# A change to a kernel

A Trainium2 kernel in raw Bass. Each change is traced through the code before it is run; then its result is given, and at the end why.

## The inputs

The reference program's inputs, by name, type and shape:

~~~text
x: float32 [8, 256, 256]
ctx_2048: float32 [8, 77, 512]
mask_BxS2_ik0: int32 [8, 77]
g_xattn: float32 [2]
g_ffn: float32 [2]
L0_xattn_b: float32 [1]
L0_ffn_gate_w: float32 [64, 256]
L0_ffn_gate_bias: float32 [64]
L0_ffn_Wg: float32 [64, 176, 256]
L0_ffn_Wu: float32 [64, 176, 256]
L0_ffn_Wd: float32 [64, 256, 176]
L0_ffn_Sg: float32 [352, 256]
L0_ffn_Su: float32 [352, 256]
L0_ffn_Sd: float32 [256, 352]
L1_xattn_w_qkv: float32 [768, 256]
L1_xattn_w_proj: float32 [256, 256]
L1_xattn_b_proj: float32 [256]
L1_ffn_norm_w: float32 [256]
L1_ffn_w1: float32 [1024, 256]
L1_ffn_w3: float32 [1024, 256]
L1_ffn_w2: float32 [256, 1024]
L1_ffn_gate_w: float32 [8, 256]
L1_ffn_a1: float32 [8, 16, 256]
L1_ffn_b1: float32 [8, 1024, 16]
L1_ffn_a3: float32 [8, 16, 256]
L1_ffn_b3: float32 [8, 1024, 16]
L1_ffn_a2: float32 [8, 16, 1024]
L1_ffn_b2: float32 [8, 256, 16]
~~~

## The kernel

This version passes the check below. Parts that the changes do not touch are left out, as marked.

~~~python
from contextlib import ExitStack
import concourse.bass as bass
from concourse import mybir
F32 = mybir.dt.float32
F32R = mybir.dt.float32r
BF16 = mybir.dt.bfloat16
FP16 = mybir.dt.float16
I32 = mybir.dt.int32
ALU = mybir.AluOpType
ACT = mybir.ActivationFunctionType
AX = mybir.AxisListType.X
P = 128
BATCH, SEQ, D = 8, 256, 256
T = BATCH * SEQ
NT = T // P
TB = SEQ // P
DC = D // P
# ... lines 18 to 26 left out
HPV = 4
GROUPS = H1 // HPV
# ... lines 29 to 32 left out
NG1 = H1 // HG1
# ... lines 34 to 60 left out
AHEAD = 3
# ... lines 62 to 65 left out
class Chain:
    def __init__(self, eng, sem):
        self.eng, self.sem, self.base, self.k = eng, sem, 0, 0
    def at(self, base):
# ... lines 70 to 78 left out
def after(eng, sem, count):
    if not (isinstance(count, int) and count <= 0):
        eng.wait_ge(sem, count)
def bass_flamingo(nc, A, out):
    with ExitStack() as ctx:
# ... lines 84 to 102 left out
        ident = sb("ident", [P, P])
        triE = sb("triE", [P, E1, E1])
        gates = sb("gates", [P, 4])
        tg = sb("tg", [P, 4])
        nS = sb("nS", [P, 2, D])
# ... lines 108 to 166 left out
        with ExitStack() as region:
# ... lines 168 to 177 left out
            wproj = s("wproj", [P, NG1, D])
# ... lines 179 to 182 left out
            rec = s("rec", [P, TB, HPV])
            recX = s("recX", [P, TB, HPV, P // HPV])
# ... lines 185 to 188 left out
            attN = s("attN", [P, NG1, SEQ])
# ... lines 190 to 268 left out
        ps = ctx.enter_context(nc.psum_tensor("ps", [P, 8, 512], F32))
# ... lines 270 to 272 left out
        dve_own, dve_sub, dve_norms, dve_turn, pool_own, pool_turn = (sem(n) for n in ("dve_own", "dve_sub", "dve_norms", "dve_turn", "pool_own", "pool_turn"))
# ... lines 274 to 306 left out
        d_s, d_mx, d_hl, d_nm, d_nd, d_pt, d_exp, d_pv, d_au, d_den, d_rx, d_att, d_pr, d_x = (
            sem(n) for n in ("d_s", "d_mx", "d_hl", "d_nm", "d_nd", "d_pt", "d_exp", "d_pv", "d_au", "d_den", "d_rx", "d_att", "d_pr", "d_x"))
        e_in, e_st, e_sel = (sem(n) for n in ("e_in", "e_st", "e_sel"))
# ... lines 310 to 322 left out
        def col(ap, t):
            return ap[:, bass.ds(t, 1)]
# ... lines 325 to 347 left out
        def table(eng, row, first, n, low, high):
            _, values = nc.values_load_multi_w_load_instructions(
                row[0:1, bass.ds(first, n)], engines=[eng.engine], min_val=low, max_val=high,
                skip_runtime_bounds_check_because="the tables are clamped to these bounds when they are made")
            return values
        EARLY_B, LATE_B = slice(0, NT - 4), slice(NT - 4, NT)
        EARLY_E, LATE_E = slice(0, NT - 2 * TB), slice(NT - 2 * TB, NT)
        def inside(j):
            return not isinstance(j, int) or 0 <= j < NRUN
        def stores_of(q):
# ... lines 358 to 366 stand in the diff
            n = len(FIRST_BANKS) if isinstance(b, int) and b == 0 else 1
            return FIRST_BANKS[j % n], j - n
        def unit_needs(j):
            return -1 if j < U_K else ROWS_OF[j][0] + U_K if j in ROWS_OF else 0
# ... lines 371 to 379 stand in the diff
        def group(b, gi):
            return GROUPS * b + gi
        def first_of(n):
            return 2 * n - 1
        def second_of(n):
            return 2 * n
# ... lines 386 to 389 left out
        def den_bank(b, gi):
            return HEAD_BANK if last_batch(b) and gi > 1 else (TB * HPV * gi + DEN_AT + AHEAD) % SCORE_BANKS
        def att_read(b, gi):
            return ATT_STEPS * (NG1 * b + gi // 2) + 1 + gi % 2
        def away_done(b, gi):
            return ATT_STEPS * (NG1 * b + gi // 2) + (ATT_STEPS if gi % 2 else 1)
# ... lines 396 to 414 stand in the diff
            b, k = (b - 1, k + STEPS) if k < 0 else (b + 1, k - STEPS) if k >= STEPS else (b, k)
            return None if isinstance(b, int) and not 0 <= b < BATCH else (b, k)
        def group_at(b, k, steps):
            n = at_step(b, k - steps)
            return (n[0], n[1] // (TB * HPV)) if n and n[1] % (TB * HPV) == 0 else None
        def units_at(b, k, later=0):
            for j, steps in enumerate(UNIT_AT):
                if steps[-1] < STEPS and k - later in steps and to_come(b + 1):
                    yield b + 1, j, steps.index(k - later), len(steps)
                if steps[-1] >= STEPS and k - later + STEPS in steps and not (isinstance(b, int) and (b == 0 or k >= STEPS)):
                    yield b, j, steps.index(k - later + STEPS), len(steps)
        def to_come(b):
            return not isinstance(b, int) or b < BATCH
        def last_batch(b):
            return isinstance(b, int) and b + 1 == BATCH
# ... lines 430 to 449 left out
        def _(sp):
# ... lines 451 to 484 left out
            for q in range(WSLOT - 1):
                sp.wait_ge(w_ld[q], 32)
                sp.sem_inc(w_ready, 1)
            sp.wait_ge(b_er, 1)
            with sp.Fori(1, E0 // WSLOT) as i:
                for q in range(WSLOT):
# ... lines 491 to 495 left out
                    sp.sem_inc(w_ready, 1)
            sp.wait_ge(w_ld[WSLOT - 1], 32 * E0 // WSLOT)
            sp.sem_inc(w_ready, 1)
# ... lines 499 to 501 left out
            for kind in range(2):
                for q in range(HPV):
                    rows, h = (2 * q + kind) * DH1, HPV * kind + q
                    sp.dma_start(wproj[rows:rows + DH1], A["wproj"][h * DH1:(h + 1) * DH1]).then_inc(ld_d, 16)
# ... lines 506 to 524 left out
            def load_values(b):
                if b >= 2:
                    sp.wait_ge(d_pv, H1 * (b - 1))
                for g in range(NG1):
                    for kind in range(2):
                        sp.dma_start(v1[0:NKEY, b % 2, 0, g, kind, :, kind, :], A["ctx"][b][:, D:2 * D].rearrange("k (g e q d) -> g e k q d", g=NG1, e=2, q=HPV)[g, kind]).then_inc(d_cv[b % 2], 16)
            def store_nT(b):
                sp.wait_ge(e_in, e_copied(b, TB - 1))
# ... lines 533 to 583 left out
        def _(pool):
# ... lines 585 to 638 left out
            def gather(b):
                need = pool.value_load(exp_row[0:1, b:b + 1], min_val=1, max_val=E0)
                pool.wait_ge(w_ready, need)
                pool.sem_inc(pool_turn, 1)
# ... lines 643 to 645 left out
                pool.indirect_dma_start(out=xg[:, b % XS, :], out_offset=None, in_=n1_rows,
                                        in_offset=bass.IndirectOffsetOnAxis(ap=idx[:, b:b + 1], axis=0)).then_inc(c_g[b % XS], 16)
# ... lines 648 to 665 left out
            def gather_row(b, s, r, k):
                u = TOPK * (TB * b + r) + k
                q = TB * s + r
                pool.indirect_dma_start(out=yg[:, q, k, :], out_offset=None, in_=y_rows,
                                        in_offset=bass.IndirectOffsetOnAxis(ap=slotG[:, u:u + 1], axis=0)).then_inc(k_half if (b, r) == (0, 1) and k < HALF_ROWS else k_ld[q], 16)
# ... lines 671 to 676 left out
            def gather_in_turn(b, n, step):
# ... lines 678 to 680 left out
                pool.wait_ge(d_mx, step + AHEAD)
                pool.sem_inc(pool_turn, 1)
# ... lines 683 to 687 left out
            own.at(own.k)
# ... lines 689 to 694 left out
            def split(k):
# ... lines 696 to 706 left out
                def part(ap, j):
                    return ap[:, j:j + 1, :] if 6 <= k < 10 else ap[:, j * RAW // 2:(j + 1) * RAW // 2]
                own.step(pool.tensor_tensor(part(low, 0), part(raw, 0), part(high, 0).bitcast(F32), ALU.subtract))
                pool.tensor_tensor(part(low, 1), part(raw, 1), part(high, 1).bitcast(F32), ALU.subtract).then_inc(r_done, 1)
            def e_power(b):
                pool.wait_ge(e_in, E_STEPS * b + E_VE)
                tiles = slice(TB * b, TB * (b + 1))
                pool.tensor_tensor(r0[:, tiles], ve[:, tiles], half[:, tiles], ALU.pow).then_inc(e_in, 1)
            def context(b, r):
                pool.wait_ge(d_ctx, 16 * b + 16)
                if not (isinstance(b, int) and b < 2):
                    pool.wait_ge(d_pt, EXPS * (b - 1))
                    pool.sem_inc(pool_turn, 1)
                rows = kM[0:DKEY, r, :, 0:NKEY]
                pool.tensor_copy(rows, kraw[0:DKEY]).then_inc(d_ck, 1)
                pool.wait_ge(d_ck, CK * b + 1)
                pool.tensor_tensor(ktmp[0:DKEY], rows.bitcast(F32), klow[0:DKEY].unsqueeze(2).broadcast_to([DKEY, HP1, NKEY]), ALU.mult).then_inc(d_ck, 1)
                pool.wait_ge(d_ck, CK * b + 2)
                pool.tensor_tensor(rows, kraw[0:DKEY], ktmp[0:DKEY], ALU.subtract).then_inc(d_ck, 1)
            def add_bias(b):
                pool.wait_ge(d_n, TB * b + TB)
# ... lines 728 to 738 stand in the diff
            def sum_rows(b, r):
                t, q = TB * b + r, TB * (b % 2) + r
                pool.wait_ge(k_ld[q], landed(b, r))
                pool.wait_ge(k_red, 2 * t)
                own.step(pool.tensor_tensor(yg[:, q, 0:2, :], yg[:, q, 0:2, :], yg[:, q, 4:6, :], ALU.add))
                own.link(pool.tensor_tensor(yg[:, q, 2:4, :], yg[:, q, 2:4, :], yg[:, q, 6:8, :], ALU.add))
# ... lines 745 to 747 left out
            def long_work(b, quarter):
# ... lines 749 to 753 left out
                if last_batch(b) and quarter == 1:
                    f_rest_nT(0)
                if last_batch(b) and quarter == 2:
                    f_masks(0)
                if last_batch(b) and quarter == 3:
                    f_rest_lT(0)
            def pool_batch(b, s, i):
# ... lines 761 to 771 left out
                for n in range(TB * TOPK):
                    at = GATHER_STEP * n
                    if to_come(b + 3):
                        gather_in_turn(b + 3, n, STEPS * b + at)
                    if at in SUM_AFTER and b and to_come(b + 2):
                        sum_rows(b + 2, SUM_AFTER.index(at))
                    if at == (FIRST_VE_AT if b == 0 else VE_AT) and to_come(b + 2):
                        power_d(b + 7, slice(s, s + 1))
                    if at == E_POW_AT and b:
# ... lines 781 to 788 stand in the diff
                    own.link(pool.memset(triE[:], 1.0))
                    pool.affine_select(out=triE[:], in_=triE[:], compare_op=ALU.is_gt, fill=0.0, base=0,
                                       pattern=[[1, E1], [-1, E1]], channel_multiplier=0).then_inc(const_ready, 1)
            def f_masks(b):
                pool.wait_ge(e_sel, SEL_DONE + SEL_STEPS * (TB * b >= EARLY_E.stop))
                after(pool, f_low, LOW_STEPS * b)
                tiles = slice(TB * b, TB * (b + 1))
                for kind in range(3):
                    pool.tensor_copy(maskS[:, kind, :, :].rearrange("p t (e r) -> p t e r", e=E1),
                                     selE[:, kind, tiles, :].unsqueeze(3).broadcast_to([P, TB, E1, R1]))
                pool.tensor_copy(maskS[:, 3, :, :], rho[:, tiles].unsqueeze(2).broadcast_to([P, TB, ER])).then_inc(f_low, 1)
# ... lines 800 to 814 left out
            pool.wait_ge(d_zero, ZERO_PIECES)
            context(0, 0)
            for n in range(NORM_GATHERS, TB * TOPK):
                gather_row(1, 1, *divmod(n, TOPK))
            pool.wait_ge(d_gate, 1)
            add_bias(0)
# ... lines 821 to 828 stand in the diff
                f_masks(b)
                f_rest_lT(b)
        @block.scalar
        def _(act):
            act.wait_ge(ld_small, 64)
            act.activation(tg[:], gates[:], ACT.Tanh).then_inc(tanh_ready, 1)
            def a_copy_nT(t, r):
                act.wait_ge(a_t, t + 1)
                after(act, a_s, t - 1)
                act.copy(nT[:, r, :, :], ps[:, 0, 0:D].rearrange("p (c n) -> p c n", c=DC)).then_inc(a_nT, 1)
# ... lines 839 to 842 left out
            def a_copy_pT(t):
                act.wait_ge(a_pt, t + 1)
                after(act, a_o, t)
                for c in range(DC):
                    act.copy(pTA[:, c * HC0:(c + 1) * HC0, :],
# ... lines 848 to 860 left out
            def b_copy_nT(t):
                r = t % 2
                act.wait_ge(b_t, t + 1)
                act.copy(turned(t), ps[:, 3 * r, 0:D].rearrange("p (c n) -> p c n", c=DC)).then_inc(b_nT, 1)
# ... lines 865 to 870 left out
            def s_y_out(t, r, i):
                act.wait_ge(c_dn, t + 1)
                after(act, s_add, t - 1)
                act.activation(yC[:, r, :], ps[:, 6, 0:D], ACT.Copy, scale=tg[:, 2:3]).then_inc(s_y, 1)
            def s_copy_hT(t):
                act.wait_ge(s_th, t + 1)
                after(act, c_dn, t)
                act.copy(hT[:], ps[0:IC, 4, :].rearrange("p (f c n) -> p f c n", f=2, c=2)).then_inc(s_hT, 1)
# ... lines 879 to 882 left out
            def s_step(t, r, i, tiles=()):
                first = isinstance(t, int) and t == 0
                for f in range(2):
# ... lines 886 to 888 left out
                    act.copy(us[:, f, :], ps[:, 2 + f, I0:GU]).then_inc(s_u, 1)
# ... lines 890 to 911 left out
            def c_copy_xT(b, n):
# ... lines 913 to 916 left out
                act.copy(xT[:, n % 2, :, :], ps[:, n % 2, 0:D].rearrange("p (c n) -> p c n", c=DC)).then_inc(c_xT, 1)
            def store_y(b, n):
                act.wait_ge(c_y, b + 1)
                act.dma_start(y_rows[bass.ds(b * P, P), :], yC[:, n % YS, :]).then_inc(c_st[n % YS], 16)
# ... lines 921 to 943 left out
            def l_copy_hT(n):
# ... lines 945 to 948 left out
                act.copy(hT[:], ps[0:IC, 5, :].rearrange("p (f c n) -> p f c n", f=2, c=2)).then_inc(l_hT, 1)
# ... lines 950 to 961 left out
            def d_unit(b, r, j):
# ... lines 963 to 965 left out
                if j < U_K:
                    i = act.copy(nTD[:], two)
                elif j == U_K:
                    i = act.copy(kqh[:, 0, :, :], two)
                elif j == U_V:
                    for kind in range(2):
                        i = act.copy(v1[:, r, 1:3, :, kind, :, kind, :].rearrange("p t g q d -> p (t g) q d"),
                                     ps[:, bank, :].rearrange("p (t e q d) -> p t e q d", t=TB * NG1, e=2, q=HPV)[:, :, kind, :, :])
                elif j == U_Q:
                    i = act.activation(kqh[:, 1, :, :], two, ACT.Copy, scale=float(DH1) ** -0.5)
                else:
                    m, p = ROWS_OF[j]
                    if m:
                        for h in range(2):
                            rows = slice(h * (P // 2), (P // 2, DKEY)[h])
                            i = act.copy(qP[rows, p:p + 2, h, :], ps[rows, bank, :].rearrange("p (c n) -> p c n", c=DC))
                    else:
                        i = act.copy(kM[0:DKEY, r, p:p + 2, NKEY:NK1], ps[0:DKEY, bank, :].rearrange("p (c n) -> p c n", c=DC))
                i.then_inc(d_ea, 1)
            def d_land(b, gi):
                act.wait_ge(d_nm, first_of(group(b, gi) + 1))
                after(act, d_nd, 16 * XROWS * group(b, gi))
                act.copy(nmT[:], ps[0:XROWS * HPV, 4, SEQ:2 * SEQ]).then_inc(d_nm, 1)
            def d_move(b, gi):
                act.wait_ge(d_nm, second_of(group(b, gi) + 1))
                for m in range(XROWS):
                    act.dma_start(qP[DKEY + m:DKEY + m + 1, 2 * gi:2 * gi + 2, :, :].rearrange("p a e n -> p (a e) n").bitcast(F32), nmT[m * HPV:(m + 1) * HPV, :]).then_inc(d_nd, 16)
            def d_exps(b, gi, i):
# ... lines 994 to 999 stand in the diff
                act.copy(attU[:], ps[:, 4, 0:SEQ]).then_inc(d_au, 1)
            def f_high_nT(b, r, i):
                act.wait_ge(f_ld[r], 16 * (i + 1))
                after(act, f_h, FC1 * (b - 1))
                act.copy(nTE[0][:, r, :, :], nA[:, r, :, :]).then_inc(f_nT, 1)
            def f_copy_masks(b, r):
                act.wait_ge(f_low, LOW_STEPS * b + LOW_TURNED)
                after(act, f_out, OUT_STEPS * (b - 1))
                act.copy(maskT[:, r, 0:2, :], ps[:, 6, :].rearrange("p (k n) -> p k n", k=2))
                act.copy(maskT[:, r, 2:4, :], ps[:, 7, :].rearrange("p (k n) -> p k n", k=2)).then_inc(f_low, 1)
            def f_high_lT(b, r):
                act.wait_ge(f_low, LOW_STEPS * b + LOW_CHOSEN)
                after(act, f_d, FC1 * (b - 1))
                act.copy(lT[0][:, r, :, :, :], lF).then_inc(f_low, 1)
            def f_copy_half():
                act.wait_ge(f_half, 1)
                act.wait_ge(d_ck, CK * BATCH)
                act.copy(maskT[:, 0, 0:2, :], ps[:, HEAD_BANK, :].rearrange("p (k n) -> p k n", k=2)).then_inc(f_half, 1)
            def f_copy_rest():
                act.wait_ge(f_low, LOW_TURNED)
                act.copy(maskT[:, 0, 2:4, :], ps[:, HEAD_BANK, :].rearrange("p (k n) -> p k n", k=2)).then_inc(f_low, 1)
# ... lines 1021 to 1023 left out
            def f_head(k):
                if k == SELECT_AT[0]:
                    e_exp(EARLY_E, 0)
                if k == HEAD_HIGH_AT:
# ... lines 1028 to 1030 left out
                if k == HEAD_HALF_AT + 1:
                    f_copy_half()
                if k == HEAD_TURN_AT + 1:
                    f_copy_rest()
                if k == HEAD_COPY_AT:
                    act.wait_ge(d_pt, EXPS * (BATCH - 1))
                    f_high_lT(0, 0)
            def d_step(b, r, k):
                if n := group_at(b, k, MOVE_AT):
                    d_move(*n)
                if n := group_at(b, k, LAND_AT):
                    d_land(*n)
                for i, at in enumerate(BANK_AT):
                    if n := group_at(b, k, at):
# ... lines 1045 to 1050 stand in the diff
                    if part == parts - 1:
                        d_unit(u, r if u is b else 1 - r, j)
            def d_batch(b, r, i):
                for k in range(STEPS):
                    d_step(b, r, k)
            for j in range(UNITS):
                d_unit(0, 0, j)
            batches(act, d_batch)
            for k in range(STEPS, STEPS + TAIL):
# ... lines 1060 to 1065 left out
            def f_high_g(b, f):
# ... lines 1067 to 1070 left out
                act.copy(gT[0][:, f % 2, :, :], gg[:, f % 2, :, :]).then_inc(f_gh, 1)
                act.wait_ge(f_gs, n + 1)
                act.copy(gsT[0][:, f % 2, :], gsum[:, f % 2, :]).then_inc(f_gsh, 1)
            def f_batch(b, r, i):
                for f in range(FC1):
                    if f == LATE_EXP_AT and isinstance(b, int) and b == 0:
                        e_exp(LATE_E, 1)
                    if f == PREP_AT + 1 and not last_batch(b):
                        f_copy_masks(b + 1, 1 - r)
                    f_silu(b, f, False)
                    if f == LOW_AT + 1 and not last_batch(b):
# ... lines 1082 to 1085 left out
                    if f == OUT_AT and not last_batch(b):
# ... lines 1087 to 1091 left out
        def _(pe):
            def mm(o, lhsT, rhs, start, stop, **kw):
                return pe.matmul(o, lhsT, rhs, start=start, stop=stop, **kw)
            def transpose_n(bank, r):
                for c in range(DC):
                    last = pe.transpose(ps[:, bank, c * P:(c + 1) * P], nS[:, r, c * P:(c + 1) * P], ident[:])
                return last
            pe.wait_ge(const_ready, 2)
            two_idents = ident[:].unsqueeze(1).broadcast_to([P, 2, P])
            def keep_busy(bank, n):
                for _ in range(n):
                    mm(ps[:, bank, 0:2 * P], ident[:], two_idents, True, True)
# ... lines 1104 to 1341 left out
            def d_unit(b, j, parts=(0, 1)):
                bank, last_unit = unit_bank(b, j)
                after(pe, d_ea, UNITS * b + last_unit + 1)
                if last_unit in RESTS:
                    pe.wait_ge(d_el, len(RESTS) * b + RESTS.index(last_unit) + 1)
                if unit_needs(j) > last_unit:
                    pe.wait_ge(d_ea, UNITS * b + unit_needs(j) + 1)
                if j < U_K:
                    pe.wait_ge(d_n, TB * b + TB)
                    for r in range(TB):
                        for c in range(DC):
                            last = pe.transpose(ps[:, bank, (c * TB + r) * P:(c * TB + r + 1) * P], nS[:, r, c * P:(c + 1) * P], ident[:])
                elif j in (U_K, U_Q):
                    at = D if j == U_K else 0
                    for g in parts:
                        for c in range(DC):
                            last = mm(ps[:, bank, g * SEQ:(g + 1) * SEQ], wqkv[:, c, at + g * P:at + (g + 1) * P], nTD[:, c, :], c == 0, c == DC - 1)
                elif j == U_V:
                    for r in parts:
                        for c in range(DC):
                            last = mm(ps[:, bank, r * D:(r + 1) * D], nTD[:, c, r * P:(r + 1) * P], wqkv[:, c, 2 * D:3 * D], c == 0, c == DC - 1)
                else:
                    m, p0 = ROWS_OF[j]
# ... lines 1365 to 1367 left out
                    for e in range(2):
                        p = p0 + e
                        o = ps[:, bank, e * SEQ:(e + 1) * SEQ]
                        mm(o, place[:, 2 - 2 * m, p % NPAR, :], kqh[:, m, p // NPAR, :], True, False)
                        last = mm(o, place[:, 3 - 2 * m, p % NPAR, :], kql[:, m, p // NPAR, :], False, True)
                if 1 in parts:
                    last.then_inc(d_p, 1)
            def d_scores(b, k, s):
                h, t = k // TB, k % TB
                if k % (TB * HPV) == 0:
# ... lines 1378 to 1380 left out
                after(pe, d_mx, STEPS * b + k - SCORE_BANKS + 1)
                mm(ps[:, k % SCORE_BANKS, 0:NKP], qP[0:DKEY, h // 2, h % 2, t * P:(t + 1) * P], kM[0:DKEY, s, h // 2, :], True, True).then_inc(d_s, 1)
            KEYS_AT = (0, NKEY, NKEY + P)
            def d_turn_max(b, gi):
                pe.wait_ge(d_hl, 2 * group(b, gi) + 2)
                after(pe, d_nm, second_of(group(b, gi)))
                after(pe, d_au, group(b, gi) - 1)
                for t in range(TB):
                    last = pe.transpose(ps[0:XROWS * HPV, 4, SEQ + t * P:SEQ + (t + 1) * P], hl[:, gi % 2, t, :, :].rearrange("p x q -> p (x q)").bitcast(F32), ident[:])
                last.then_inc(d_nm, 1)
            def d_across(b, gi, i, s):
                if i == 0:
                    pe.wait_ge(d_nd, 16 * XROWS * (group(b, gi) + 1))
                after(pe, d_exp, EXPS * b + BANKS * gi + i - 2)
                for half in range(2):
                    h, c = HPV * gi + (2 * i + half) // 3, (2 * i + half) % 3
                    last = mm(ps[:, 5 + i % 3, half * SEQ:(half + 1) * SEQ], kM[:, s, h // 2, KEYS_AT[c]:KEYS_AT[c] + P], qP[:, h // 2, h % 2, :], True, True)
                last.then_inc(d_pt, 1)
            def d_values(b, gi, s, i):
# ... lines 1400 to 1402 left out
                after(pe, d_au, group(b, gi))
                after(pe, d_nm, second_of(min(group(b, gi) + 2, GROUPS * BATCH) if isinstance(b, int) else group(b, gi) + 2))
                for c, rows in enumerate((NKEY, P, P)):
                    for q in range(HPV):
                        last = mm(ps[32 * q:32 * (q + 1), 4, 0:SEQ], v1[0:rows, s, c, gi // 2, gi % 2, q, :, :].rearrange("p a d -> p (a d)"),
                                  pT[0:rows, pT_slot(gi, q // 2), q % 2, c, :], c == 0, c == 2, skip_group_check=True)
                        if c == 2:
                            last.then_inc(d_pv, 1)
            def d_dens(b, gi):
                pe.wait_ge(d_au, group(b, gi) + 1)
                after(pe, d_den, second_of(group(b, gi)))
# ... lines 1414 to 1420 stand in the diff
                last.then_inc(d_den, 1)
            def d_return(b, gi):
                pe.wait_ge(d_rx, first_of(group(b, gi) + 1))
                after(pe, d_att, att_read(b, gi - 1) if gi else ATT_STEPS * NG1 * b)
                after(pe, d_x, TB * b)
                if gi and not (isinstance(b, int) and b == 0):
                    pe.wait_ge(e_in, E_STEPS * b)
# ... lines 1428 to 1448 stand in the diff
                for r in range(TB):
                    for c in range(DC):
                        last = mm(ps[:, bank, at + r * E1:at + (r + 1) * E1], nTs[:, c, r * P:(r + 1) * P], ga13[:, c, 0:E1], c == 0, c == DC - 1)
                last.then_inc(e_in, 1)
            def head_masks(kind):
                for j in range(2):
                    for t in range(TB):
                        at = j * SEQ + t * P
                        last = pe.transpose(ps[:, HEAD_BANK, at:at + P], maskS[:, kind + j, t, :], ident[:])
                return last
            def f_head(k):
                if k == HEAD_HALF_AT:
# ... lines 1461 to 1464 left out
                if k == HEAD_TURN_AT:
                    pe.wait_ge(f_half, 2)
                    head_masks(2).then_inc(f_low, 1)
                if k == HEAD_RANKS_AT:
                    f_ranks(0, 0, HEAD_BANK)
            def f_ranks(b, r, bank):
                pe.wait_ge(f_low, LOW_STEPS * b + LOW_COPIED)
                for m in range(2):
                    for c in range(DC):
                        last = mm(ps[:, bank, m * SEQ:(m + 1) * SEQ], ga13[:, c, E1 + m * ER:E1 + (m + 1) * ER],
                                  nA[:, r, c, :], c == 0, c == DC - 1)
                last.then_inc(f_low, 1)
            def split_products(o, stationary, moving, start, stop, **kw):
                for n, (a, b) in enumerate(((0, 0), (0, 1), (1, 0))):
                    last = mm(o, stationary[a], moving[b], start and n == 0, stop and n == 2, **kw)
                return last
            def f_base(b, r, f, m):
                for c in range(DC):
                    split_products(ps[:, f % 4, m * SEQ:(m + 1) * SEQ], [w[:, m, c, f * P:(f + 1) * P] for w in w13],
                                   [n[:, r, c, :] for n in nTE], m == 0 and c == 0, False, skip_group_check=True)
            def d_step(b, s, i, k):
                if n := group_at(b, k, DEN_AT):
                    d_dens(*n)
                if n := at_step(b, k + AHEAD):
                    d_scores(*n, s if k + AHEAD < STEPS else 1 - s)
                if n := group_at(b, k, TURN_AT):
                    d_turn_max(*n)
                for bank, at in enumerate(BANK_AT):
                    if n := group_at(b, k, at):
                        d_across(*n, bank, s if n[0] is b else 1 - s)
                if n := group_at(b, k, VALUES_AT):
                    d_values(*n, s if n[0] is b else 1 - s, i if n[0] is b or s else i - 1)
# ... lines 1497 to 1509 stand in the diff
                    f_head(k)
            def d_batch(b, s, i):
                for k in range(STEPS):
                    d_step(b, s, i, k)
            pe.wait_ge(d_zero, ZERO_PIECES)
            for j in range(UNITS):
                d_unit(0, j)
            for k in range(AHEAD):
# ... lines 1518 to 1523 left out
                    f_base(0, 0, f, m)
            pe.wait_ge(r_done, 12)
            pe.wait_ge(f_nT, NT_LOW)
            pe.wait_ge(d_mx, STEPS * BATCH)
            for k in range(STEPS, STEPS + TAIL):
# ... lines 1529 to 1541 stand in the diff
            def late_turn():
                pe.wait_ge(e_in, E_STEPS * (BATCH - 1) + E_NORMED[1])
                for r in range(TB):
                    for c in range(DC):
                        last = pe.transpose(ps[:, 6, r * D + c * P:r * D + (c + 1) * P], nS[:, r, c * P:(c + 1) * P], ident[:])
                    last.then_inc(e_in, 1)
            def f_masks(b):
                if isinstance(b, int) and b == 1:
                    pe.wait_ge(e_in, E_STEPS * BATCH)
                pe.wait_ge(f_low, LOW_STEPS * b + LOW_MASKS)
                for kind in range(4):
                    for t in range(TB):
                        at = (kind % 2) * SEQ + t * P
                        last = pe.transpose(ps[:, 6 + kind // 2, at:at + P], maskS[:, kind, t, :], ident[:])
                last.then_inc(f_low, 1)
            def f_low_rank(r, f, m, which):
                return split_products(ps[:, f % 4, m * SEQ:(m + 1) * SEQ], [w[:, m, f * P:(f + 1) * P] for w in b13],
                                      [n[:, r, which, m, :] for n in lT], False, True, skip_group_check=True)
# ... lines 1560 to 1569 left out
            def f_free(b, f):
                if f == 0:
                    pe.wait_ge(f_nT, NT_STEPS * b + NT_LOW)
                if f == 3 and isinstance(b, int) and b == 0:
                    pe.wait_ge(d_x, NT)
# ... lines 1575 to 1580 left out
            def f_down(b, f):
# ... lines 1582 to 1589 left out
                for t in range(TB):
                    last = split_products(ps[:, 4, t * D:(t + 1) * D], [g[:, f % 2, t * P:(t + 1) * P] for g in gsT],
                                          [w[:, f, ER:ER + D] for w in aw2], f == 0 and t == 0, False, skip_group_check=True)
                last.then_inc(f_dn, 1)
            def f_low_out(b):
                pe.wait_ge(f_out, OUT_STEPS * b + OUT_ADDED)
                for t in range(TB):
                    last = mm(ps[:, 4, t * D:(t + 1) * D], um[:, 0, t * P:(t + 1) * P], b2T[:], False, True, skip_group_check=True)
# ... lines 1598 to 1622 left out
        def _(dve):
# ... lines 1624 to 1697 left out
            def a_step(t, r, i):
# ... lines 1699 to 1712 left out
                dve.tensor_tensor(oA[:], o[:, :, 0:DH0], recA[:].unsqueeze(2).broadcast_to([P, H0, DH0]), ALU.mult).then_inc(a_od, 1)
# ... lines 1714 to 1757 left out
            def choose(tiles):
# ... lines 1759 to 1798 left out
                dve.tensor_tensor(rw_, rw_, ssum_.unsqueeze(2).broadcast_to([P, nt, E0]), ALU.mult).then_inc(b_rw, 1)
# ... lines 1800 to 1871 left out
            def c_step(j, i, n):
                dve.wait_ge(c_g[n % XS], 16 * (turn(i, n, XS) + 1))
                after(dve, c_y, j - XS + 1)
                dve.tensor_scalar(wS[:, n % XS:n % XS + 1], xg[:, n % XS, bass.ds(D - 1 + regs["expert"][n], 1)], 0.0, None, ALU.add).then_inc(c_w, 1)
# ... lines 1876 to 1883 left out
            def clear(n):
# ... lines 1885 to 1896 left out
                elif n == 11:
                    dve.tensor_reduce(rec[:], ident[:].rearrange("p (q e d) -> p e q d", q=HPV, e=2), AX, ALU.add).then_inc(d_zero, 1)
                elif n == 12:
                    dve.wait_ge(d_zero, n)
                    dve.tensor_reduce(halves[:], rec[:], AX, ALU.add).then_inc(d_zero, 1)
# ... lines 1902 to 1908 left out
            def e_ve_in(b):
# ... lines 1910 to 1913 left out
                dve.tensor_scalar(ve[:, tiles], rr[:, tiles], LN_EPS * RMS_EPS, None, ALU.add).then_inc(e_in, 1)
# ... lines 1915 to 1917 left out
            def e_norm(b, r):
                dve.wait_ge(d_p, min(UNITS * (b + 2) + 1, UNITS * BATCH))
                after(dve, e_in, E_STEPS * b)
                norm(TB * b + r, r, rr).then_inc(e_in, 1)
            def e_copy(b, r, bank, at):
                dve.wait_ge(e_in, e_turned(b, r))
                after(dve, e_st, 16 * b)
                dve.wait_ge(ld_e, 16 * 5)
                dve.tensor_tensor(nTs[:, :, r * P:(r + 1) * P], ps[:, bank, at:at + D].rearrange("p (c n) -> p c n", c=DC),
                                  nwP[:].unsqueeze(2).broadcast_to([P, DC, P]), ALU.mult).then_inc(e_in, 1)
            def e_take(b, bank, at):
                dve.wait_ge(e_in, E_STEPS * b + E_LOGITS)
                dve.tensor_copy(lg[:, TB * b:TB * (b + 1), :], ps[:, bank, at:at + TB * E1].rearrange("p (t e) -> p t e", t=TB)).then_inc(e_in, 1)
            def select(tiles, phase, gt, eq, part):
# ... lines 1932 to 1938 left out
                if part == 0:
                    dve.wait_ge(e_in, E_STEPS * (tiles.stop // TB))
# ... lines 1941 to 1980 left out
            def d_reduce(b, s, r, part):
# ... lines 1982 to 1985 left out
                cols = slice(part * D // 2, (part + 1) * D // 2)
                dve.tensor_reduce(ysum[:, q, cols], yg[:, q, :, cols].rearrange("p k d -> p d k"), AX, ALU.add).then_inc(k_red, 1)
            def d_sum(b, s, r):
                t = TB * b + r
                sub.at(sum_step(b) + r)
                dve.wait_ge(k_red, 2 * t + 2)
                dve.scalar_tensor_tensor(out=x[:, bass.ds(t, 1), :], in0=ysum[:, TB * s + r, None, :], scalar=tg[:, 2:3],
                                         in1=x[:, bass.ds(t, 1), :], op0=ALU.mult, op1=ALU.add).then_inc(k_used, 1)
                dve.wait_ge(k_used, t + 1)
                sub.step(dve.bn_stats(stD[:, s, r, :], x[:, bass.ds(t, 1), :].rearrange("p t d -> p (t d)")))
            def d_ve(b, s):
                sub.at(sum_step(b) + TB)
# ... lines 1998 to 2002 left out
            def d_rstd(b, s):
                sub.at(sum_step(b) + 2 * TB)
                newton(pow_ready, b + 5, r0D[:, s, :], r1D[:, s, :], veD[:, s, :], rstdD[:, s, :], 1.0, sub)
            def d_norm(b, s):
                for r in range(TB):
                    after(dve, d_p, UNITS * (b - 1) + 1)
                    after(dve, e_in, E_STEPS * (b - 2))
                    dve.tensor_scalar(nS[:, r, None, :], x[:, bass.ds(TB * b + r, 1), :], mvD[:, s, r, 0:1],
                                      rstdD[:, s, r:r + 1], ALU.subtract, ALU.mult).then_inc(d_n, 1)
            def d_rest(b, j):
                dve.wait_ge(d_ea, UNITS * b + j + 1)
                m = int(j == U_Q)
# ... lines 2015 to 2017 left out
            def d_max(b, k):
                gi, q, t = k // TB // HPV, k // TB % HPV, k % TB
                dve.wait_ge(d_s, STEPS * b + k + 1)
                dve.tensor_reduce(nmx[:, gi % 2, t, q:q + 1], ps[:, k % SCORE_BANKS, 0:NK1], AX, ALU.max, negate=True).then_inc(d_mx, 1)
            def d_split_max(b, gi):
                n = group(b, gi)
                dve.wait_ge(d_mx, STEPS * b + TB * HPV * (gi + 1))
# ... lines 2025 to 2028 left out
            def d_recs(b, gi):
                dve.wait_ge(d_den, first_of(group(b, gi) + 1))
                if n := at_step(b, TB * HPV * gi + DEN_AT + AHEAD):
                    dve.wait_ge(d_s, STEPS * n[0] + n[1] + 1)
                after(dve, d_rx, first_of(group(b, gi)) if not isinstance(b, int) or group(b, gi) else 0)
                dve.reciprocal(rec[:].rearrange("p t h -> p (t h)"), ps[:, den_bank(b, gi), NKP:NKP + TB * HPV]).then_inc(d_den, 1)
            def d_att_out(b, gi):
                g, kind = divmod(gi, 2)
                dve.wait_ge(d_rx, second_of(group(b, gi) + 1))
                if kind == 0:
                    after(dve, d_pr, TB * b)
                dve.scalar_tensor_tensor(out=attU[:] if kind else attN[:, g, :], in0=attU[:], scalar=halves[:, kind:kind + 1],
                                         in1=ps[:, 3, 0:SEQ], op0=ALU.mult, op1=ALU.mult).then_inc(d_att, 1)
                if kind:
                    dve.wait_ge(d_att, att_read(b, gi))
                    dve.tensor_tensor(attN[:, g, :], attN[:, g, :], attU[:], ALU.add).then_inc(d_att, 1)
# ... lines 2045 to 2053 stand in the diff
            def second_batch(k):
                if k in SECOND_REDUCE_AT:
                    d_reduce(1, 1, *divmod(SECOND_REDUCE_AT.index(k), 2))
                for r in range(TB):
                    if k == SECOND_SUMS_AT[r]:
                        d_sum(1, 1, r)
# ... lines 2060 to 2063 left out
            def e_step(b, k):
                if k == E_VE_AT:
                    e_ve_in(b)
                if k == E_RSTD_AT:
                    e_rstd(b)
                for r in range(TB):
# ... lines 2070 to 2076 stand in the diff
                dve.wait_ge(f_low, LOW_STEPS * b + LOW_RANKS)
                both = ps[:, bank, :].rearrange("p (m n) -> p m n", m=2)
                for which, kind in enumerate((0, 2)):
                    last = dve.tensor_tensor(lF[:, which, :, :], both, maskT[:, r, kind, None, :].broadcast_to([P, 2, SEQ]), ALU.mult)
                last.then_inc(f_low, 1)
            def d_step(b, k):
                if n := group_at(b, k, DEN_AT):
                    d_recs(*n)
                if n := at_step(b, k + AHEAD):
                    d_max(*n)
                if n := group_at(b, k, SPLIT_AT):
                    d_split_max(*n)
                if n := group_at(b, k, ATT_AT):
                    d_att_out(*n)
            def d_batch(b, r, i):
                for k in range(STEPS):
# ... lines 2093 to 2095 left out
                    if k == (SECOND_NORM_AT if b == 0 else 0) and not last_batch(b):
                        d_norm(b + 1, 1 - r)
                    if to_come(b + 2):
                        reduce_at, sums_at, ve_at = (FIRST_REDUCE_AT, FIRST_SUMS_AT, FIRST_VE_AT) if b == 0 else (REDUCE_AT, SUMS_AT, VE_AT)
                        if k in reduce_at and b == 0:
                            d_reduce(b + 2, r, *divmod(reduce_at.index(k), 2))
                        if k in sums_at:
                            d_sum(b + 2, r, sums_at.index(k))
# ... lines 2104 to 2107 left out
                    for t in range(TB):
                        if k == RES_AT[t] and not (isinstance(b, int) and b == 0):
# ... lines 2110 to 2112 left out
                    if last_batch(b):
                        if k == SELECT_AT[0]:
                            dve.wait_ge(d_p, UNITS * BATCH)
                            dve.wait_ge(d_pt, EXPS * (BATCH - 1))
                        if k in SELECT_AT:
                            select(EARLY_E, 0, gtE, eqE, SELECT_AT.index(k))
                        if k == HEAD_LOW_AT:
                            f_low_in(0, 0, HEAD_BANK)
                    for j in RESTS:
                        if k == UNIT_AT[j][-1] + 2 and not last_batch(b):
                            d_rest(b + 1, j)
            dve.tensor_scalar(bproj[:], bproj[:], tg[:, 1:2], None, ALU.mult).then_inc(d_gate, 1)
# ... lines 2125 to 2127 left out
            def l_sum(n):
                t = NEARLY + n
                dve.wait_ge(l_dn, n + 1)
                dve.scalar_tensor_tensor(out=x[:, t:t + 1, :], in0=ps[:, 6 + n % 2, None, 0:D], scalar=tg[:, 2:3],
# ... lines 2132 to 2150 left out
            def d_first(b):
                for part in range(2):
                    d_reduce(b, b, 0, part)
# ... lines 2154 to 2159 left out
            d_norm(0, 0)
            for j in RESTS:
                d_rest(0, j)
            for k in range(AHEAD):
                d_max(0, k)
            for b in range(BATCH):
# ... lines 2166 to 2171 stand in the diff
            e_rstd(BATCH - 1)
            for r in range(TB):
                e_norm(BATCH - 1, r)
            total[0] += NT
            def f_gated(b, f, second):
                n = chunk(b, f)
# ... lines 2178 to 2201 left out
            def f_result(b):
                dve.wait_ge(f_out, OUT_STEPS * b + OUT_DONE)
                after(dve, o_st, 16 * b)
                for r in range(TB):
                    t = TB * b + r
                    dve.scalar_tensor_tensor(out=yE[:, r, None, :], in0=ps[:, 4, None, r * D:(r + 1) * D], scalar=wE[:, 0, bass.ds(t, 1)],
                                             in1=x[:, bass.ds(t, 1), :], op0=ALU.mult, op1=ALU.add).then_inc(f_y, 1)
            def f_batch(b, r, i):
                for f in range(FC1):
                    if isinstance(b, int) and b == 0:
                        for s in range(TB):
                            if f == LATE_TURN_AT + 1:
                                e_copy(BATCH - 1, s, 6, s * D)
                        if f == LATE_LOGITS_AT + 1:
                            e_take(BATCH - 1, 7, 0)
                        for part in LATE_SELECT_AT.get(f, ()):
                            select(LATE_E, 1, gtL, eqL, part)
                    if f == OUT_AT and not (isinstance(b, int) and b == 0):
                        f_low_mid(b - 1, 1 - r)
                    if f == LOW_AT + 1 and not last_batch(b):
                        f_low_in(b + 1, 1 - r, 6)
# ... lines 2223 to 2244 left out
        for part in range(3):
# ... lines 2246 to 2297 left out
~~~

## The check

Each version is built for the chip and then run in the instruction-level simulator with its race detector on. The run must end, and the outputs must be finite and agree with the reference within bounds. A version can fail by a data race, a semaphore race, a deadlock, NaN or inf, wrong values, a read of memory that it has not written, or a refusal by the build. The simulator fills memory that was never written with NaN and refuses most reads of bytes that still belong to an earlier tile.

## Change 1, to the kernel above

~~~diff
--- before.py
+++ after.py
@@ -358,9 +358,9 @@
             return (NRUN - q + YS - 1) // YS
         STEPS = TB * H1
         CK = 3
-        U_K, U_Q, U_V = 1, 2, 5
-        ROWS_OF = {3: (0, 0), 4: (1, 0), 6: (0, 2), 7: (1, 2), 8: (0, 4), 9: (0, 6), 10: (1, 4), 11: (1, 6)}
-        UNIT_AT = ((11,), (13, 14), (16, 17), (19,), (21,), (23, 24), (26,), (28,), (33,), (35,), (37,), (40,))
+        U_K, U_Q, U_V = 1, 2, 6
+        ROWS_OF = {3: (0, 0), 4: (1, 0), 5: (0, 2), 7: (1, 2), 8: (0, 4), 9: (0, 6), 10: (1, 4), 11: (1, 6)}
+        UNIT_AT = ((12,), (14, 15), (18, 19), (22,), (24,), (26,), (28, 29), (33,), (35,), (37,), (39,), (43,))
         RESTS = (U_K, U_Q)
         FIRST_BANKS = (2, 5, 6)
         def unit_bank(b, j):
@@ -371,9 +371,9 @@
         def rows_units(h0):
             return max(j for j, (_, p) in ROWS_OF.items() if 2 * p <= h0)
         SCORE_BANKS = 2
-        TURN_AT, LAND_AT, MOVE_AT = 6, 7, 8
-        BANK_AT = (10, 11, 12, 14, 15, 16)
-        VALUES_AT, AWAY_AT, DEN_AT, SPREAD_AT, RETURN_AT, ATT_AT = 18, 19, 21, 22, 24, 25
+        TURN_AT, LAND_AT, MOVE_AT = 7, 8, 9
+        BANK_AT = (12, 13, 14, 16, 17, 18)
+        VALUES_AT, AWAY_AT, DEN_AT, SPREAD_AT, RETURN_AT, ATT_AT = 20, 21, 23, 24, 26, 27
         SPLIT_AT = 5
         TAIL = (GROUPS - 1) * TB * HPV + ATT_AT + 1 - STEPS
         ATT_STEPS = 3
@@ -396,19 +396,19 @@
         REDUCE_AT, SUMS_AT, VE_AT, RSTD_AT = (9, 11, 14, 16), (13, 15), 20, 28
         FIRST_REDUCE_AT, FIRST_SUMS_AT, FIRST_VE_AT = (11, 13, 16, 18), (15, 20), 22
         SECOND_REDUCE_AT, SECOND_SUMS_AT, SECOND_VE_AT, SECOND_RSTD_AT, SECOND_NORM_AT = (0, 1, 2, 3), (4, 4), 5, 8, 9
-        PROJ_AT, RES_AT = ((18, 19), (20, 21)), (20, 22)
-        E_VE_AT, E_POW_AT, E_RSTD_AT, E_NORM_AT = 22, 24, 25, (26, 26)
-        E_TURN_AT, E_COPY_AT, E_LOGITS_AT, E_TAKE_AT = (27, 29), (28, 30), 31, 31
+        PROJ_AT, RES_AT = (20, 21), (22, 23)
+        E_VE_AT, E_POW_AT, E_RSTD_AT, E_NORM_AT = 23, 24, 26, (26, 27)
+        E_TURN_AT, E_COPY_AT, E_LOGITS_AT, E_TAKE_AT = 28, (29, 29), 30, 31
         ZERO_PIECES = 13
-        SELECT_AT = tuple(range(10, 21))
-        HEAD_HIGH_AT, HEAD_HALF_AT, HEAD_TURN_AT, HEAD_RANKS_AT, HEAD_LOW_AT, HEAD_COPY_AT = 13, 25, 27, 29, 31, 33
+        SELECT_AT = tuple(range(14, 25))
+        HEAD_HIGH_AT, HEAD_HALF_AT, HEAD_TURN_AT, HEAD_RANKS_AT, HEAD_LOW_AT, HEAD_COPY_AT = 14, 28, 30, 32, 34, 36
         HEAD_BANK = 2
         E_VE, E_POW, E_NORMED, E_LOGITS, E_TAKEN, E_STEPS = 1, 2, (3, 4), 9, 10, 10
         SEL_LESS, SEL_EXP, SEL_DONE, SEL_STEPS = 1, 2, 3, 3
         def e_turned(b, r):
-            return E_STEPS * b + (6 if last_batch(b) else 5 + 2 * r)
+            return E_STEPS * b + 6
         def e_copied(b, r):
-            return E_STEPS * b + (7 + r if last_batch(b) else 6 + 2 * r)
+            return E_STEPS * b + 7 + r
         LATE_TURN_AT, LATE_LOGITS_AT, LATE_EXP_AT = 1, 2, 5
         LATE_SELECT_AT = {4: (0,), 5: (1, 2, 3), 6: (4, 5, 6), 7: (7, 8, 9, 10)}
         def at_step(b, k):
@@ -728,11 +728,6 @@
                 for r in range(TB):
                     rows = x[:, bass.ds(TB * b + r, 1), :].rearrange("p t d -> p (t d)")
                     pool.tensor_tensor(rows, rows, bproj[:], ALU.add).then_inc(d_bias, 1)
-            def spread_rec(b, gi):
-                pool.wait_ge(d_den, second_of(group(b, gi) + 1))
-                after(pool, d_rx, second_of(group(b, gi)))
-                pool.sem_inc(pool_turn, 1)
-                pool.tensor_copy(recX[:], rec[:].unsqueeze(3).broadcast_to([P, TB, HPV, P // HPV])).then_inc(d_rx, 1)
             GATHER_STEP = STEPS // (TB * TOPK)
             SUM_AFTER = (6, 10)
             CONTEXT_AT = 10
@@ -781,8 +776,6 @@
                         e_power(b - 1)
                     if at == CONTEXT_AT and b and to_come(b + 1):
                         context(b + 1, 1 - s)
-                    if n_at := group_at(b, at, SPREAD_AT):
-                        spread_rec(*n_at)
                     if (n + 1) % 4 == 0:
                         long_work(b, n // 4)
                 if b == BATCH - 2:
@@ -821,8 +814,6 @@
             context(1, 1)
             for b in range(BATCH):
                 pool_batch(b, b % 2, b // 2)
-            for gi in range(2, GROUPS):
-                spread_rec(BATCH - 1, gi)
             e_power(BATCH - 1)
             for b in range(1, BATCH):
                 f_rest_nT(b)
@@ -994,6 +985,10 @@
                 act.wait_ge(d_pt, EXPS * b + BANKS * gi + i + 1)
                 after(act, d_pv, H1 * b + HPV * (gi if i >= 3 else gi - 1))
                 act.activation(pT_bank(gi, i), ps[:, 5 + i % 3, :], ACT.Exp).then_inc(d_exp, 1)
+            def d_spread(b, gi):
+                act.wait_ge(d_den, second_of(group(b, gi) + 1))
+                after(act, d_rx, second_of(group(b, gi)))
+                act.copy(recX[:], rec[:].unsqueeze(3).broadcast_to([P, TB, HPV, P // HPV])).then_inc(d_rx, 1)
             def d_away(b, gi):
                 act.wait_ge(d_pv, H1 * b + HPV * (gi + 1))
                 after(act, d_att, away_done(b, gi - 1) if gi else ATT_STEPS * NG1 * b)
@@ -1045,6 +1040,8 @@
                         d_exps(*n, i)
                 if n := group_at(b, k, AWAY_AT):
                     d_away(*n)
+                if n := group_at(b, k, SPREAD_AT):
+                    d_spread(*n)
                 if last_batch(b):
                     f_head(k)
                 for u, j, part, parts in units_at(b, k, 1):
@@ -1414,7 +1411,8 @@
                 if den_bank(b, gi) == HEAD_BANK:
                     pe.wait_ge(f_low, LOW_CHOSEN)
                 else:
-                    pe.wait_ge(d_mx, STEPS * b + TB * HPV * gi + DEN_AT + AHEAD - 1)
+                    before = TB * HPV * gi + DEN_AT + AHEAD - 1
+                    pe.wait_ge(d_mx, STEPS * b + (min(before, STEPS) if last_batch(b) else before))
                 ones_at = ident[:].rearrange("p (q e d) -> p q e d", q=HPV, e=2)
                 for t in range(TB):
                     last = mm(ps[:, den_bank(b, gi), NKP + HPV * t:NKP + HPV * (t + 1)], attU[:, t * P:(t + 1) * P], ones_at[:, :, 1 - gi % 2, 0], True, True)
@@ -1428,21 +1426,20 @@
                 for t in range(TB):
                     last = pe.transpose(ps[:, 3, t * P:(t + 1) * P], recX[:, t, :, :].rearrange("p h n -> p (h n)"), ident[:])
                 last.then_inc(d_rx, 1)
-            def d_project(b, t, part):
-                if part == 0:
-                    pe.wait_ge(d_att, ATT_STEPS * NG1 * (b + 1))
-                    after(pe, d_x, TB * b + t)
-                for g in range(part * NG1 // 2, (part + 1) * NG1 // 2):
-                    last = mm(ps[:, 3, D:2 * D], attN[:, g, t * P:(t + 1) * P], wproj[:, g, :], g == 0, g == NG1 - 1)
-                if part:
-                    last.then_inc(d_pr, 1)
-            def e_turn(b, r):
-                pe.wait_ge(e_in, E_STEPS * b + E_NORMED[1] if r == 0 else e_copied(b, 0))
+            def d_project(b, t):
+                pe.wait_ge(d_att, ATT_STEPS * NG1 * (b + 1))
+                after(pe, d_x, TB * b)
+                for g in range(NG1):
+                    last = mm(ps[:, 3, t * D:(t + 1) * D], attN[:, g, t * P:(t + 1) * P], wproj[:, g, :], g == 0, g == NG1 - 1, skip_group_check=True)
+                last.then_inc(d_pr, 1)
+            def e_turn(b):
+                pe.wait_ge(e_in, E_STEPS * b + E_NORMED[1])
                 pe.wait_ge(d_x, TB * (b + 1))
                 pe.wait_ge(d_att, att_read(b + 1, 0))
-                for c in range(DC):
-                    last = pe.transpose(ps[:, 3, D + c * P:D + (c + 1) * P], nS[:, r, c * P:(c + 1) * P], ident[:])
-                last.then_inc(e_in, 1)
+                for r in range(TB):
+                    for c in range(DC):
+                        last = pe.transpose(ps[:, 3, r * D + c * P:r * D + (c + 1) * P], nS[:, r, c * P:(c + 1) * P], ident[:])
+                    last.then_inc(e_in, 1)
             def e_logits(b, bank, at):
                 pe.wait_ge(ld_e, 16 * 5)
                 pe.wait_ge(e_in, e_copied(b, TB - 1))
@@ -1497,13 +1494,13 @@
                 if n := group_at(b, k, RETURN_AT):
                     d_return(*n)
                 for t in range(TB):
-                    if k in PROJ_AT[t] and not (isinstance(b, int) and b == 0):
-                        d_project(b - 1, t, PROJ_AT[t].index(k))
+                    if k == PROJ_AT[t] and not (isinstance(b, int) and b == 0):
+                        d_project(b - 1, t)
                 for u, j, part, parts in units_at(b, k):
                     d_unit(u, j, (part,) if parts > 1 else (0, 1))
                 if not (isinstance(b, int) and b == 0):
-                    if k in E_TURN_AT:
-                        e_turn(b - 1, E_TURN_AT.index(k))
+                    if k == E_TURN_AT:
+                        e_turn(b - 1)
                     if k == E_LOGITS_AT:
                         e_logits(b - 1, 3, D)
                 if last_batch(b):
@@ -1529,13 +1526,11 @@
                 d_step(BATCH - 1, 1, (BATCH - 1) // 2, k)
                 if k in BASE_AT:
                     f_base(0, 0, *divmod(BASE_AT.index(k), 2))
-            d_project(BATCH - 1, 0, 0)
-            d_project(BATCH - 1, 0, 1)
             pe.wait_ge(f_low, LOW_CHOSEN)
             pe.wait_ge(d_den, second_of(GROUPS * BATCH))
             first_base(2)
-            d_project(BATCH - 1, 1, 0)
-            d_project(BATCH - 1, 1, 1)
+            for t in range(TB):
+                d_project(BATCH - 1, t)
             pe.wait_ge(d_exp, EXPS * BATCH)
             pe.wait_ge(d_au, GROUPS * BATCH)
             pe.wait_ge(d_nm, second_of(GROUPS * BATCH))
@@ -2045,9 +2040,9 @@
             def d_residual(b, r):
                 t = TB * b + r
                 own.at(total[0] + t)
-                dve.wait_ge(d_pr, t + 1)
+                dve.wait_ge(d_pr, TB * (b + 1))
                 dve.wait_ge(d_bias, t + 1)
-                dve.scalar_tensor_tensor(out=x[:, bass.ds(t, 1), :], in0=ps[:, 3, None, D:2 * D], scalar=tg[:, 1:2],
+                dve.scalar_tensor_tensor(out=x[:, bass.ds(t, 1), :], in0=ps[:, 3, None, r * D:(r + 1) * D], scalar=tg[:, 1:2],
                                          in1=x[:, bass.ds(t, 1), :], op0=ALU.mult, op1=ALU.add).then_inc(d_x, 1)
                 dve.wait_ge(d_x, t + 1)
                 own.step(tile_stats(t))
@@ -2070,7 +2065,7 @@
                     if k == E_NORM_AT[r]:
                         e_norm(b, r)
                     if k == E_COPY_AT[r]:
-                        e_copy(b, r, 3, D)
+                        e_copy(b, r, 3, r * D)
                 if k == E_TAKE_AT:
                     e_take(b, 3, D)
             def f_low_in(b, r, bank):
@@ -2166,6 +2161,8 @@
                 d_batch(b, b % 2, b // 2)
             for k in range(STEPS, STEPS + TAIL):
                 d_step(BATCH - 1, k)
+                if k == HEAD_LOW_AT:
+                    f_low_in(0, 0, HEAD_BANK)
             for t in range(TB):
                 d_residual(BATCH - 1, t)
             e_ve_in(BATCH - 1)
~~~

### Trace

1. The hunks in order.
- Unit tables: U_V goes to 6, row unit (0,2) goes to 5, and UNIT_AT is retimed. Touches d_ea, d_p and bank 2.
- Pipeline offsets: TURN +1; BANK, VALUES, DEN, SPREAD, RETURN and ATT +2. TAIL follows.
- PROJ, RES, most E_*, SELECT and HEAD times move; e_turned/e_copied get one form.
- Pool loses spread_rec (recX, d_rx, pool_turn) at three places.
- ScalarE gains d_spread and calls it in d_step.
- d_dens clamps its d_mx wait in the last batch.
- d_project does one t whole into bank 3 columns t*D; e_turn does both r into r*D.
- The PE calls follow, the tail projections included.
- d_residual waits for both projections and reads r*D; e_copy reads r*D.
- The VectorE tail gets f_low_in at HEAD_LOW_AT.

2. Sizes. d_values writes 32 rows from two kinds of d columns, so DH1 is 16 and D = 256 gives H1 = 16. Then NG1 = 2, GROUPS = 4, STEPS = 32, EXPS = 24, UNITS = 12. TAIL = 24+27+1-32 = 20, steps 32 to 51; ATT of group 3 is at 51, which fits.

3. Units. Outside batch 0 unit j uses bank 2 and waits for unit j-1's copy. Is a copy ever needed before its ScalarE step? ScalarE copies one step after the last part: unit 3 at 22/23, 4 at 24/25, 5 at 26/27, 6 at 28,29/30, 7 at 33/34, 8 at 35/36, 9 at 37/38, 10 at 39/40, 11 at 43/44. Each PE step lies after its predecessor's copy. The rests: `UNIT_AT[j][-1] + 2` gives 17 and 21 on VectorE; PE needs them at 18 and 22. No pair straddles 32, so units_at yields every unit once. Batch 0 uses banks 2, 5, 6 with last_unit j-3; unit 5 needs unit 1 and waits for unit 2 and its rest. Unit 6 (U_V) waits for unit 3, hence nTD's copy too. Closed.

4. qP has one copy, so do new rows overwrite rows that are still read? d_across of groups 0 to 3 runs at 12-18, 20-26, 28-34, 36-42. Copies into qP land at 25, 34, 40, 44, each later than the last read of its group. Reading by scores: group 0 of the next batch is issued from step 29 (copy 25), group 1 at 37 (34), group 2 at 45 (40), group 3 at 53 (44). The semaphore waits of these copies are in lines left out and unaltered; the step order suits them.

5. Bank 4: turn(g) at 8g+7 waits `after(pe, d_au, group(b, gi) - 1)`, away(g-2) at 8g+5. values(g) at 8g+20 waits for land(g+1) at 8g+16. No cycle and no overlap.

6. Denominators. den_bank is (8gi+26) % 2 = 0, as (8gi+24) % 2 was. d_dens waits d_mx 32b+8gi+25, so the maximum of score 8gi+24, the bank's previous tenant, is read. Score 8gi+26 is issued after d_dens, and d_recs waits for it: `dve.wait_ge(d_s, STEPS * n[0] + n[1] + 1)`. Score 8gi+28 needs the maximum of 8gi+26, which follows d_recs on VectorE. In the last batch gi = 1 would ask for 33 of 32; min makes it 32, total 256, reached. Without the clamp it would hang; with it, it closes. For gi = 1 of batch 7 at_step gives None, so no wait on an absent score.

7. After that, bank 0 is rewritten by f_base at BASE_AT in the tail. Is d_recs(7,1) finished by then? It reads bank 0 at VectorE step 31 (formerly 29), and PE learns of it through `pe.wait_ge(d_rx, first_of(group(b, gi) + 1))` in d_return(7,1), now at 34 (formerly 32). A BASE_AT entry of 32 or 33 for f = 0 would have lost its order. BASE_AT and any wait inside lines 1518 to 1523 are left out, so this remains a possibility, not a finding. From 34 on d_step precedes f_base and it closes.

8. d_spread on ScalarE. It reads rec after d_den 2(g+1), which is d_recs's increment, and writes recX after d_rx 2g, the transposes of the previous group. d_recs waits d_rx 2g-1, the previous spread. All counts keep their producer's place, only the engine changes. An fp32 SBUF-to-SBUF copy with three free dims and a zero step is ordinary for the engine. In-order deadlock? ScalarE step 24 waits VectorE step 23, which waits PE's score at step 23, which waits d_away at ScalarE 21. Acyclic. The tail reaches spread(7,3) at 48, given that the tail calls d_step in the omitted lines 1060-1065.

9. The removed Pool block also incremented pool_turn. Every printed use is an increment; no printed line waits on it with a count. Lines left out might, but none is shown.

10. Bank 3. return(b-1,3) at local 18 and d_att_out at 19, then d_project at 20, 21 over both halves: `pe.wait_ge(d_att, ATT_STEPS * NG1 * (b + 1))` means columns 0:256 have been read. The second t's start clears bits over the bank, but by the Trainium skill's PSUM page first_mm clears bits and not data, and t = 0's group is already complete. d_residual waits `TB * (b + 1)`, so VectorE never reads the bank while PE writes t = 1. d_return(b,0) at 26 waits d_x TB*b; att_out at 27; e_turn at 28 waits d_x and att_read before overwriting both halves.

11. e_in counts: ve 1, pow 2, norms 3 and 4, turns 5 and 6, copies 7 and 8, logits 9, take 10. e_copy waits 6, so both transposes are complete before either read. e_logits overwrites D onward only after 8. d_return(b,1), at local 2 of the next batch, waits e_in 10b, so the take has been read. The late turn in bank 6 already increments twice, so the one form fits it.

12. e timing: residuals 22, 23; e_ve 23; Pool's e_power at 24, a multiple of GATHER_STEP 2; rstd 26; norms 26, 27. e_norm's nS needs unit 0 transposed, at 12. d_norm(b+1) waits e_in 10(b-1). Closed.

13. Head of the last batch. VectorE selects at 14 to 24; its d_p 96 is reached at PE 11 and d_pt 168 at PE 10. Pool's f_masks(0) after at = 22 may wait for VectorE 24, then e_power(6) follows before VectorE 26. Does VectorE up to 24 need Pool behind that? No; the spread is now on ScalarE. Then PE 28, ScalarE 29, PE 30, ScalarE 31, PE 32, VectorE 34, ScalarE 36: each waits on an earlier step. HEAD_LOW_AT 34 no longer occurs in `range(STEPS)`, so only the new tail call fires, once. d_dens(7,2) at 39 waits LOW_CHOSEN from 34. Pool's f_rest_lT may wait there, but nothing earlier needs Pool.

14. Tail projections come after first_base(2), which waits all d_den; attN and bank 3 are complete by d_att 48. No cycle, since the residuals come later.

15. No printed line breaks. The riskiest new access is e_turn's transpose over columns 0:256 of bank 3, closed by `pe.wait_ge(d_att, att_read(b + 1, 0))`. The remaining doubt is BASE_AT against d_recs(7,1), a possible bank-0 race. The forecast is a pass.

Verdict before the run: it passes the check (chance of passing: 77 in 100).

### Result

The version passed the check. It also gave the right result on a Trainium2 chip.

## Why change 1 passed

A near version deadlocked:

~~~text
DeadlockException: Deadlock detected!
simulate(): machine quiescent with 9 timeline(s) still parked — deadlock:
  Core 0: ACT waits for PL, PL waits for ACT.
  The program has branches, so an instruction said to be still to come may never run.
  Core 0: ACT is stuck at I-6744 (TensorCopy, kernel.py:1008): f_low (Sem235) is 4 and must be >= 5. PL I-4620 (TensorTensor, kernel.py:800) would add 1, but PL is stuck at it; 30 more instructions would add to it.
  Core 0: PL is stuck at I-4620 (TensorTensor, kernel.py:800): f_low (Sem235) is 4 and must be >= 6. ACT I-6744 (TensorCopy, kernel.py:1008) would add 1, but ACT is stuck at it; 30 more instructions would add to it.
[cut]
~~~

From that version to this one:

~~~diff
--- before.py
+++ after.py
@@ -2162,4 +2162,6 @@
             for k in range(STEPS, STEPS + TAIL):
                 d_step(BATCH - 1, k)
+                if k == HEAD_LOW_AT:
+                    f_low_in(0, 0, HEAD_BANK)
             for t in range(TB):
                 d_residual(BATCH - 1, t)
~~~

The easiest break was the f_low chain at the head of the last batch. `HEAD_LOW_AT` moves from 31 to 34, but d_batch on VectorE tests it inside `for k in range(STEPS)` with STEPS = 32, so that call can no longer fire. The new tail lines `if k == HEAD_LOW_AT:` / `f_low_in(0, 0, HEAD_BANK)` make it fire once, since the tail runs k = 32 to 51.

The near version lacks exactly these two lines. For batch 0 the printed increments to f_low are Pool's f_masks (1), PE's head_masks(2) (2), ScalarE's f_copy_rest (3), PE's f_ranks (4), VectorE's f_low_in (5) and f_high_lT (6). The message shows f_low at 4, ACT needing 5 and PL needing 6. The ACT copy is f_high_lT's `act.copy(lT[0]...`, waiting for LOW_CHOSEN. PL's instruction is likely in f_rest_lT, whose body is left out. The message blames ACT and PL; the missing VectorE increment is the root.

The rule comes from the code: every awaited count needs an increment that is issued. In the passing version the ranks at PE step 32 precede the choice at VectorE 34, which precedes ScalarE's copy at 36. The simulator pass and the reported chip run are separate pieces of evidence.

The trace in hindsight. Step 13 decided it: 34 is outside `range(STEPS)`, and the tail call supplies the increment that the near version lacked.

Step 3 is false in "Each PE step lies after its predecessor's copy": unit 11 goes out at 43, so its ScalarE copy is at 44, local step 12 of the next batch, the same step as unit 0's PE work at 12. `after(pe, d_ea, UNITS * b + last_unit + 1)` supplies the order there, not the step numbers.

Step 7 (BASE_AT) and step 9 (waits on pool_turn) rested on left-out lines, as did the qP waits in step 4 and ScalarE's tail in step 8. The pass shows no failure from any of them in this version.

To carry over. When a retiming moves a step constant past the end of a loop, here 31 to 34 against STEPS = 32, check on each engine that the guarded call still fires in the tail and that its semaphore increment is issued once.
